# A change to a kernel

A Trainium2 kernel in raw Bass. Each change is traced through the code before it is run; then its result is given, and at the end why.

## The inputs

From the reference program:

~~~python
kernel_name = 'mk_xattn_ffn_d2_seqx_r8_b74d92'
~~~

The reference program's inputs, by name, type and shape:

~~~text
x: float32 [8, 128, 128]
ctx_1024: float32 [8, 128, 128]
L0_xattn_Wq1: float32 [128, 512]
L0_xattn_Wk1: float32 [128, 512]
L0_xattn_Wv1: float32 [128, 512]
L0_xattn_Wq2: float32 [128, 512]
L0_xattn_Wk2: float32 [128, 512]
L0_xattn_Wv2: float32 [128, 512]
L0_xattn_alpha_attn: float32 []
L0_xattn_Wout: float32 [512, 128]
L0_xattn_bout: float32 [128]
L0_ffn_Wg: float32 [128, 8]
L0_ffn_We: float32 [128, 128]
L0_ffn_be: float32 [128]
L1_xattn_Wq: float32 [128, 512]
L1_xattn_Wk: float32 [128, 512]
L1_xattn_Wv: float32 [128, 512]
L1_xattn_Wo: float32 [512, 128]
L1_xattn_bo: float32 [128]
L1_ffn_router_w: float32 [8, 128]
L1_ffn_W1: float32 [8, 128, 512]
L1_ffn_b1: float32 [8, 512]
L1_ffn_W2: float32 [8, 512, 128]
L1_ffn_b2: float32 [8, 128]
~~~

## The kernel

This version passes the check below. Parts that the changes do not touch are left out, as marked.

~~~python
from contextlib import ExitStack
import concourse.bass as bass
from concourse import mybir
ALU = mybir.AluOpType
ACT = mybir.ActivationFunctionType
AX = mybir.AxisListType
F32 = mybir.dt.float32
BF16 = mybir.dt.bfloat16
I32 = mybir.dt.int32
U32 = mybir.dt.uint32
F16 = mybir.dt.float16
EPS = 1e-5
def two_layers(nc, x, ctx_1024, L0_xattn_Wq1, L0_xattn_Wk1, L0_xattn_Wv1, L0_xattn_Wq2, L0_xattn_Wk2,
               L0_xattn_Wv2, L0_xattn_alpha_attn, L0_xattn_Wout, L0_xattn_bout, L0_ffn_Wg, L0_ffn_We,
               L0_ffn_be, L1_xattn_Wq, L1_xattn_Wk, L1_xattn_Wv, L1_xattn_Wo, L1_xattn_bo,
               L1_ffn_router_w, L1_ffn_W1, L1_ffn_b1, L1_ffn_W2, L1_ffn_b2, out):
    NT, P, D = x.shape
    INNER = L0_xattn_Wq1.shape[1]
    DH = 64
    H = INNER // DH
    C = INNER // P
    E = L0_ffn_Wg.shape[1]
    FF = L1_ffn_W1.shape[2]
    FC = FF // P
    T = NT * P
    SCALE = float(DH) ** -0.5
    CAP0 = T // E
    CAP1 = -(-(T * 5) // (E * 4))
    REM = CAP1 - P
    GR = -(-(E - 1) * REM // P)
    ST = E - 1 + GR
    PER = P // REM
    FAR = 2048.0
    ROW = 2 * D
# ... lines 35 to 37 left out
    with ctx:
        def sb(name, shape, dt=F32):
            return ctx.enter_context(nc.sbuf_tensor(name, shape, dt))
        def sems(names):
            return [ctx.enter_context(nc.semaphore(n)) for n in names.split()]
        m0, m1, s_even, s_odd, t_even, t_odd, o_a, o_b = [
            ctx.enter_context(nc.psum_tensor(n, [P, 512], F32))
            for n in ("m0", "m1", "s_even", "s_odd", "t_even", "t_odd", "o_a", "o_b")]
        s_bank, t_bank = (s_even, s_odd), (t_even, t_odd)
        def chunks(bank):
            return bank[:, :].rearrange("p (c n) -> p c n", c=C)
        ident = sb("ident", [P, P])
        ones = sb("ones", [P, P], BF16)
        before = sb("before", [P, P], BF16)
# ... lines 52 to 57 left out
        token = sb("token", [P, 2, NT])
        b20_x = sb("b20_x", [P, NT, D])
        wq1, wk1, wv1, wq2, wk2, wv2, wq, wk, wv = [
            sb(n, [D, INNER]) for n in "wq1 wk1 wv1 wq2 wk2 wv2 wq wk wv".split()]
        wout = sb("wout", [P, C, D])
        wo = sb("wo", [P, C, D])
        we_wg = sb("we_wg", [D, D + E])
        rw_rows = sb("rw_rows", [E, D])
        rw_t = sb("rw_t", [D, E])
        w1 = sb("w1", [D, E, FF])
        w2 = sb("w2", [P, E, FC, D])
        b1_rows = sb("b1_rows", [E * FC, P])
        b1_t = sb("b1_t", [P, E * FC])
        b2_rows = sb("b2_rows", [E, D])
        b2_t = sb("b2_t", [D, E])
        bout_b, be_b, bo_b, b20_b = [sb(n, [P, D]) for n in "bout_b be_b bo_b b20_b".split()]
        alpha = sb("alpha", [P, 4])
        x_in = sb("x_in", [P, D])
        ctx_in = sb("ctx_in", [P, D])
        stat_n, mv_n, rstd_n = sb("stat_n", [P, 6]), sb("mv_n", [P, 2]), sb("rstd_n", [P, 2])
        xn = sb("xn", [P, D])
        xc_t = sb("xc_t", [D, 2, P])
        xb = sb("xb", [P, D])
        q1, k1, q2, k2 = [sb(n, [P, C, P]) for n in "q1 k1 q2 k2".split()]
        v1, v2 = [sb(n, [P, H, DH]) for n in "v1 v2".split()]
        probs = sb("probs", [P, 2, C, P])
        probs_t = sb("probs_t", [P, 2, C, P])
        low = sb("low", [P, 2, C])
        wsum = sb("wsum", [P, 2, C])
        rsum = sb("rsum", [P, 2, C])
        att_at = sb("att_at", [P, C, P])
# ... lines 89 to 122 left out
        s_idx = sb("s_idx", [P, ST], U32)
        prob_row = sb("prob_row", [P, T])
        ahead = sb("ahead", [P, NT, T], BF16)
        ties = sb("ties", [P, NT, P], BF16)
        hid0 = sb("hid0", [P, FC, T])
        acc = sb("acc", [P, NT, D])
        xg = sb("xg", [P, ST, ROW])
        xg_t = sb("xg_t", [D, E - 1, CAP1])
        hid = sb("hid", [P, 2, FC, CAP1])
        y_t = sb("y_t", [D, E - 1, P])
        y_last = sb("y_last", [D, E - 1, REM])
        y_rows = sb("y_rows", [P, ST, D])
        rows_dram = nc.dram_tensor("rows_dram", [T, ROW], F32, kind="Internal").ap()
        x_in_s, ctx_in_s, alpha_in, wq2_in, wk1_in, wv1_in, wq1_in, wk2_in, wv2_in, wv_in = sems(
            "x_in_s ctx_in_s alpha_in wq2_in wk1_in wv1_in wq1_in wk2_in wv2_in wv_in")
        bout_in, small_in, late_a_in, stage_b_in, w1_in, w2_in = sems(
            "bout_in small_in late_a_in stage_b_in w1_in w2_in")
        const_s, alpha_exp, alpha_s, rw_mm, small_s = sems(
            "const_s alpha_exp alpha_s rw_mm small_s")
        n_mv, n_rstd, n_xn, n_mm, n_sb, xb_s = sems(
            "n_mv n_rstd n_xn n_mm n_sb xb_s")
        q2_mm, q2_sb, k1_mm, k1_sb, v1_mm, v1_sb, q1_mm, q1_sb, k2_mm, k2_sb, v2_mm, v2_sb = sems(
            "q2_mm q2_sb k1_mm k1_sb v1_mm v1_sb q1_mm q1_sb k2_mm k2_sb v2_mm v2_sb")
        kl_mm, kl_sb, vl_mm, vl_sb, vl_moved = sems("kl_mm kl_sb vl_mm vl_sb vl_moved")
        d1_mm, d2_mm, dl_mm, d1_low, d2_low, dl_low, d1_exp, d2_exp, dl_exp = sems(
            "d1_mm d2_mm dl_mm d1_low d2_low dl_low d1_exp d2_exp dl_exp")
        d1_rec, d2_rec, dl_rec, d1_w, d2_w, dl_w = sems("d1_rec d2_rec dl_rec d1_w d2_w dl_w")
        d1_tmm, d2_tmm, dl_tmm = sems("d1_tmm d2_tmm dl_tmm")
        d1_tsb = sems("d1_tsb_even d1_tsb_odd")
        d2_tsb = sems("d2_tsb_even d2_tsb_odd")
        dl_tsb = sems("dl_tsb_even dl_tsb_odd")
        oa_mm, oa_sb, x1_mm, x1_s = sems("oa_mm oa_sb x1_mm x1_s")
        def half(n, par):
            return 2 * n - 1 + par
        def both(n):
            return 2 * n
# ... lines 159 to 171 left out
        hid0_mm, hid0_sb, y0_mm, b20_x_s, acc_s, acc_out, xgt_mm, xgt_sb = sems(
            "hid0_mm hid0_sb y0_mm b20_x_s acc_s acc_out xgt_mm xgt_sb")
        xg_in = sems("xg0_in xg1_in xg2_in xg3_in xg4_in xg5_in xg6_in xg7_in xg8_in")
        hid_mm, hid_sb_act, hid_sb_dve, yt_mm, yt_sb, yr_mm, yr_sb, out_s = sems(
            "hid_mm hid_sb_act hid_sb_dve yt_mm yt_sb yr_mm yr_sb out_s")
        block = ctx.enter_context(nc.Block())
        def before_d1(k, c, d2_s, dl_s):
            return (dl_s, k - 1) if c else (d2_s, k)
# ... lines 180 to 182 left out
        GATHER_FOR = [[0, 7], [1], [2], [3], [4, 8], [5], [6]]
        GATHERS = [j for js in GATHER_FOR for j in js]
        ROWS_OF = {1: [0], 2: [1], 3: [2], 4: [3, 7], 5: [4], 6: [5], 7: [6, 8]}
        ROWS = [j for e in range(1, E) for j in ROWS_OF[e]]
        def rows_used(j):
            return (E - 1 - PER) * REM if j == E else P
        def experts_of(j):
            e0 = PER * (j - (E - 1))
            return slice(e0, min(e0 + PER, E - 1))
        @block.sync
        def _(sp):
            sp.dma_start(x_in[:, :], x[0]).then_inc(x_in_s, 16)
            sp.dma_start(wq2[:, :], L0_xattn_Wq2).then_inc(wq2_in, 16)
            sp.dma_start(wk1[:, :], L0_xattn_Wk1).then_inc(wk1_in, 16)
            sp.dma_start(wv1[:, :], L0_xattn_Wv1).then_inc(wv1_in, 16)
            sp.dma_start(wq1[:, :], L0_xattn_Wq1).then_inc(wq1_in, 16)
            sp.dma_start(wk2[:, :], L0_xattn_Wk2).then_inc(wk2_in, 16)
            sp.dma_start(wv[:, :], L1_xattn_Wv).then_inc(wv_in, 16)
            sp.dma_start(wv2[:, :], L0_xattn_Wv2).then_inc(wv2_in, 16)
            sp.dma_start(wk[:, :], L1_xattn_Wk).then_inc(late_a_in, 16)
            sp.dma_start(wout[:, :, :], L0_xattn_Wout.rearrange("(c p) n -> p c n", p=P)).then_inc(late_a_in, 16)
            sp.dma_start(be_b[:, :], L0_ffn_be.rearrange("(a d) -> a d", a=1).broadcast_to([P, D])).then_inc(stage_b_in, 16)
            sp.dma_start(we_wg[:, 0:D], L0_ffn_We).then_inc(stage_b_in, 16)
            sp.dma_start(we_wg[:, D:D + E], L0_ffn_Wg).then_inc(stage_b_in, 16)
            sp.dma_start(bo_b[:, :], L1_xattn_bo.rearrange("(a d) -> a d", a=1).broadcast_to([P, D])).then_inc(stage_b_in, 16)
            sp.dma_start(wq[:, :], L1_xattn_Wq).then_inc(stage_b_in, 16)
            sp.dma_start(wo[:, :, :], L1_xattn_Wo.rearrange("(c p) n -> p c n", p=P)).then_inc(stage_b_in, 16)
            sp.dma_start(b20_b[:, :], L1_ffn_b2[0:1, :].broadcast_to([P, D])).then_inc(w2_in, 16)
            w1_d = L1_ffn_W1.rearrange("e p f -> p e f")
            w2_d = L1_ffn_W2.rearrange("e (c p) n -> p e c n", p=P)
            sp.dma_start(w1[:, 0, :], w1_d[:, 0, :]).then_inc(w1_in, 16)
            sp.dma_start(w2[:, 0, :, :], w2_d[:, 0, :, :]).then_inc(w2_in, 16)
            rows_to = rows_dram.rearrange("(t p) d -> p t d", p=P)
            def next_tile(n):
                sp.wait_ge(n_xn, n)
                sp.wait_ge(xb_s, n)
                sp.dma_start(x_in[:, :], x[bass.ds(n, 1)].rearrange("a p d -> (a p) d")).then_inc(x_in_s, 16)
                sp.wait_ge(n_mm, n)
                sp.dma_start(ctx_in[:, :], ctx_1024[bass.ds(n, 1)].rearrange("a p d -> (a p) d")).then_inc(ctx_in_s, 16)
                sp.dma_start(w1[:, bass.ds(n, 1), :].rearrange("p a f -> p (a f)"),
                             w1_d[:, bass.ds(n, 1), :].rearrange("p a f -> p (a f)")).then_inc(w1_in, 16)
                sp.dma_start(w2[:, bass.ds(n, 1), :, :].rearrange("p a c n -> p (a c) n"),
                             w2_d[:, bass.ds(n, 1), :, :].rearrange("p a c n -> p (a c) n")).then_inc(w2_in, 16)
            next_tile(1)
            next_tile(2)
            with sp.Fori(3, NT) as n:
                next_tile(n)
                sp.wait_ge(x3_all_s, n - 2)
                sp.wait_ge(h_all_s, n - 2)
                sp.dma_start(rows_to[:, bass.ds(n - 3, 1), :].rearrange("p a d -> p (a d)"),
                             rows_all[:, bass.ds(n - 3, 1), :].rearrange("p a d -> p (a d)")).then_inc(rows_stored, 16)
            sp.wait_ge(x3_all_s, NT - 2)
            sp.wait_ge(h_all_s, NT - 2)
            sp.dma_start(rows_to[:, NT - 3, :], rows_all[:, NT - 3, :]).then_inc(rows_stored, 16)
            sp.wait_ge(c_h, NT - 1)
            sp.dma_start(rows_to[:, NT - 2, :], rows_all[:, NT - 2, :]).then_inc(rows_stored, 16)
            sp.wait_ge(c_h, NT)
            sp.dma_start(rows_to[:, NT - 1, :], rows_all[:, NT - 1, :]).then_inc(rows_stored, 16)
            for g in range(2):
                sp.wait_ge(acc_s, g + 1)
                sp.dma_start(out.rearrange("t p d -> p t d")[:, 4 * g:4 * g + 4, :],
                             acc[:, 4 * g:4 * g + 4, :]).then_inc(acc_out, 16)
            sp.wait_ge(acc_out, 32)
        @block.gpsimd
        def _(pool):
            nc.gpsimd.memset(ident[:, :], 0.0).then_inc(const_s, 1)
            nc.gpsimd.memset(ones[:, :], 1.0).then_inc(const_s, 1)
            nc.gpsimd.memset(minus_half[:, :], -0.5).then_inc(const_s, 1)
            nc.gpsimd.memset(eps_col[:, :], EPS).then_inc(const_s, 1)
            pool.wait_ge(const_s, 4)
            nc.gpsimd.affine_select(out=ident[:, :], in_=ident[:, :], compare_op=ALU.not_equal, fill=1.0, base=0,
                                    pattern=[[-1, P]], channel_multiplier=1).then_inc(const_s, 1)
            def rstd(mv, r, mv_s, r_s, n):
                pool.wait_ge(mv_s, both(n))
                nc.gpsimd.tensor_tensor(r[:, 0:1], mv[:, 1:2], eps_col[:, :], ALU.add).then_inc(r_s, 1)
                pool.wait_ge(r_s, both(n) - 1)
                nc.gpsimd.tensor_tensor(r[:, 1:2], r[:, 0:1], minus_half[:, :], ALU.pow).then_inc(r_s, 1)
            def residual(k):
                pool.wait_ge(x_in_s, 16 * (k + 1))
                nc.gpsimd.tensor_tensor(xb[:, :], x_in[:, :], bout_b[:, :], ALU.add).then_inc(xb_s, 1)
            rstd(mv_n, rstd_n, n_mv, n_rstd, 1)
            pool.dma_start(alpha[:, 0:1], L0_xattn_alpha_attn.rearrange("(a b) -> a b", a=1).broadcast_to([P, 1])).then_inc(alpha_in, 16)
            nc.gpsimd.affine_select(out=before[:, :], in_=ones[:, :], compare_op=ALU.is_gt, fill=0.0, base=0,
                                    pattern=[[1, P]], channel_multiplier=-1).then_inc(const_s, 1)
            nc.gpsimd.memset(pick_sum[:, :], 0.0).then_inc(const_s, 1)
            for e in range(E):
                nc.gpsimd.memset(first_first[:, e:e + 1], float(E - e)).then_inc(const_s, 1)
            pool.wait_ge(bout_in, 16)
            residual(0)
            def count_choice(n):
                pool.wait_ge(loc_mm, n)
                nc.gpsimd.tensor_tensor(pick_sum[:, :], pick_sum[:, :], pick[:, :], ALU.add).then_inc(pick_sum_s, 1)
            def x2_and_bias(n, c):
                pool.wait_ge(x2_s, n)
                if c:
                    pool.wait_ge(x3_s, n - 1)
                nc.gpsimd.tensor_tensor(xb2[:, :], x2[:, :], bo_b[:, :], ALU.add).then_inc(xb2_s, 1)
            def move_vl(n, c):
                pool.wait_ge(vl_sb, n)
                if c:
                    pool.wait_ge(ob_mm, n - 1)
                nc.gpsimd.tensor_tensor(pool_carrier[:, :], eps_col[:, :], eps_col[:, :], ALU.add)
                nc.gpsimd.tensor_copy(vl[:, :, :], vl_next[:, :, :]).then_inc(vl_moved, 1)
            def step(k, b, c, nxt):
                nA, nB, nC = k + 1, k, k - 1
# ... lines 288 to 296 left out
                if c:
                    pool.wait_ge(x3_s, nC)
                    nc.gpsimd.tensor_copy(rows_all[:, bass.ds(k - 2, 1), D:2 * D].rearrange("p a d -> p (a d)"),
                                          x3[:, :]).then_inc(x3_all_s, 1)
                if b:
                    move_vl(nB, c)
                if c:
                    pool.wait_ge(c_h, nC)
                    nc.gpsimd.tensor_copy(rows_all[:, bass.ds(k - 2, 1), 0:D].rearrange("p a d -> p (a d)"),
                                          h_c[:, :]).then_inc(h_all_s, 1)
                    pool.wait_ge(ct_sb, nC)
                    nc.gpsimd.tensor_copy(ht_all[:, bass.ts(k - 2, P)], h_ct[:, :]).then_inc(ht_all_s, 1)
                rstd(mv_b, rstd_b, b_mv, b_rstd, nA)
                if nxt:
                    pool.wait_ge(x1_s, nA)
                    residual(k + 1)
            step(0, False, False, True)
# ... lines 314 to 317 left out
            nc.gpsimd.iota(ranks_of[:, :], [[1, CAP1]], base=0, channel_multiplier=0,
                           allow_small_or_imprecise_dtypes=True).then_inc(const_s, 1)
            nc.gpsimd.memset(pick_id[:, :, :, :], 0.0).then_inc(const_s, 1)
            pool.wait_ge(stage_b_in, 96)
            step(1, True, False, True)
            with pool.Fori(2, NT - 1) as k:
# ... lines 324 to 328 left out
            x2_and_bias(NT, True)
            pool.wait_ge(w2_in, 16 * (NT + 1))
            pool.wait_ge(x3_all_s, NT - 2)
            for t in range(NT - 1):
                nc.gpsimd.tensor_tensor(b20_x[:, t, :], rows_all[:, t, D:2 * D], b20_b[:, :], ALU.add).then_inc(b20_x_s, 1)
            rstd(mv_c, rstd_c, c_mv, c_rstd, NT)
            pool.wait_ge(x3_s, NT)
            nc.gpsimd.tensor_tensor(b20_x[:, NT - 1, :], rows_all[:, NT - 1, D:2 * D], b20_b[:, :], ALU.add).then_inc(b20_x_s, 1)
            pool.wait_ge(rows_stored, 16 * NT)
            pool.wait_ge(g_idx_s, 1)
            for j in GATHERS:
                nc.gpsimd.indirect_dma_start(
                    out=xg[:, j, :], out_offset=None,
                    in_=rows_dram, in_offset=bass.IndirectOffsetOnAxis(ap=g_idx[:, j:j + 1], axis=0),
                    bounds_check=T - 1, oob_is_err=False).then_inc(xg_in[j], 16)
            pool.wait_ge(acc_out, 32)
            pool.wait_ge(s_idx_s, 1)
            for i, j in enumerate(ROWS):
                w = rows_used(j)
                pool.wait_ge(yr_sb, i + 1)
                nc.gpsimd.indirect_dma_start(
                    out=out.rearrange("t p d -> (t p) d"),
                    out_offset=bass.IndirectOffsetOnAxis(ap=s_idx[0:w, j:j + 1], axis=0),
                    in_=y_rows[0:w, j, :], in_offset=None, bounds_check=T - 1, oob_is_err=False).then_inc(out_s, 16)
            pool.wait_ge(out_s, 16 * ST)
        @block.scalar
        def _(act):
            act.dma_start(ctx_in[:, :], ctx_1024[0]).then_inc(ctx_in_s, 16)
            act.dma_start(bout_b[:, :], L0_xattn_bout.rearrange("(a d) -> a d", a=1).broadcast_to([P, D])).then_inc(bout_in, 16)
            act.dma_start(rw_rows[:, :], L1_ffn_router_w).then_inc(small_in, 16)
            act.dma_start(b1_rows[:, :], L1_ffn_b1.rearrange("e (c p) -> (e c) p", p=P)).then_inc(small_in, 16)
            act.dma_start(b2_rows[:, :], L1_ffn_b2).then_inc(small_in, 16)
            def out_of_psum(dst, src, mm, done, n):
                act.wait_ge(mm, n)
                nc.scalar.copy(dst, src).then_inc(done, 1)
            def queries(dst, src, mm, done, n):
                act.wait_ge(mm, n)
                nc.scalar.activation(dst, src, ACT.Copy, scale=-SCALE).then_inc(done, 1)
            def exp_half(par, low_s, tmm_before, n_before, done, n):
                act.wait_ge(low_s, half(n, par))
                if not (isinstance(n_before, int) and n_before == 0):
                    act.wait_ge(tmm_before, half(n_before, par))
                for c in range(C):
                    last = nc.scalar.activation(probs[:, par, c, :], chunks(s_bank[par])[:, c, :], ACT.Exp,
                                                bias=low[:, par, c:c + 1], scale=-1.0, accum_out=wsum[:, par, c:c + 1])
                last.then_inc(done, 1)
            def turned(par, tmm, tsb, n):
                act.wait_ge(tmm, half(n, par))
                nc.scalar.copy(probs_t[:, par, :, :], chunks(t_bank[par])).then_inc(tsb[par], 1)
            def by_head(bank):
                return bank[:, :].rearrange("p (h d) -> p h d", h=H)
            act.wait_ge(alpha_in, 16)
            nc.scalar.activation(alpha[:, 1:2], alpha[:, 0:1], ACT.Exp, scale=-1.0).then_inc(alpha_exp, 1)
            def gate_exp(n):
                act.wait_ge(g_less, n)
                nc.scalar.activation(lg[:, 1, :], lg[:, 0, :], ACT.Exp, accum_out=gate[:, 1:2]).then_inc(g_exp, 1)
# ... lines 385 to 427 left out
            def hidden0(u):
                c, t0, t1, bank = HID0[u]
                w = (t1 - t0) * P
                at = c * P if bank is m1 and t0 == NT - 1 else 0
                act.wait_ge(hid0_mm, u + 1 if t0 < NT - 1 else len(HID0))
                nc.scalar.activation(hid0[:, c, t0 * P:t1 * P], bank[:, at:at + w], ACT.Relu,
                                     bias=b1_t[:, c:c + 1]).then_inc(hid0_sb, 1)
# ... lines 435 to 465 left out
            def gathered(g):
                act.wait_ge(xgt_mm, g + 1)
                for i, j in enumerate(GATHER_FOR[g]):
                    src = t_odd[:, i * P:i * P + rows_used(j)]
                    if j < E - 1:
                        last = nc.scalar.copy(xg_t[:, j, 0:P], src)
                    else:
                        last = nc.scalar.copy(xg_t[:, experts_of(j), P:CAP1], src.rearrange("p (e r) -> p e r", r=REM))
                last.then_inc(xgt_sb, 1)
            def hidden(e):
                act.wait_ge(hid_mm, 2 * (e - 1) + 1)
                for c in range(2):
                    last = nc.scalar.activation(hid[:, e % 2, c, :], (m0, s_even)[e % 2][:, c * CAP1:(c + 1) * CAP1],
                                                ACT.Relu, bias=b1_t[:, e * FC + c:e * FC + c + 1])
                last.then_inc(hid_sb_act, 1)
            def expert_out(e):
                act.wait_ge(yt_mm, e)
                nc.scalar.activation(y_t[:, e - 1, :], t_even[:, 0:P], ACT.Identity, bias=b2_t[:, e:e + 1])
                nc.scalar.activation(y_last[:, e - 1, :], t_even[:, P:CAP1], ACT.Identity,
                                     bias=b2_t[:, e:e + 1]).then_inc(yt_sb, 1)
            gathered(0)
            for e in range(1, E):
                hidden(e)
                if e < E - 1:
                    gathered(e)
                if e > 1:
                    expert_out(e - 1)
            expert_out(E - 1)
        @block.vector
        def _(dve):
            V = nc.vector
            def stats(src, stat, mv, mv_s, n):
                V.bn_stats(stat[:, :], src).then_inc(mv_s, 1)
                dve.wait_ge(mv_s, both(n) - 1)
                V.tensor_copy(carrier[:, :], stat[:, 0:1])
                V.bn_aggr(mv[:, :], stat[:, :]).then_inc(mv_s, 1)
            def normed(dst, src, mv, r, r_s, done, n):
                dve.wait_ge(r_s, both(n))
                V.tensor_scalar(dst, src, mv[:, 0:1], r[:, 1:2], ALU.subtract, ALU.mult).then_inc(done, 1)
            def copy(dst, src, mm, done, n):
                dve.wait_ge(mm, n)
                V.tensor_copy(dst, src).then_inc(done, 1)
            def lowest(mm, low_s, exp_before, n_before, n):
                dve.wait_ge(mm, n)
                for par in range(2):
                    if not (isinstance(n_before, int) and n_before == 0):
                        dve.wait_ge(exp_before, half(n_before, par))
                    V.tensor_reduce(low[:, par, :], chunks(s_bank[par]), AX.X, ALU.min).then_inc(low_s, 1)
            def divide(par, exp_s, rec, done, n, by):
                dve.wait_ge(exp_s, half(n, par))
                V.reciprocal(rsum[:, par, :], wsum[:, par, :]).then_inc(rec, 1)
                dve.wait_ge(rec, half(n, par))
                V.scalar_tensor_tensor(out=probs[:, par, :, :], in0=probs[:, par, :, :], scalar=by,
                                       in1=rsum[:, par, :].unsqueeze(2).broadcast_to([P, C, P]),
                                       op0=ALU.mult, op1=ALU.mult).then_inc(done, 1)
# ... lines 521 to 524 left out
            dve.wait_ge(alpha_exp, 1)
            V.tensor_scalar(alpha[:, 1:2], alpha[:, 1:2], 1.0, None, ALU.add).then_inc(alpha_s, 1)
            dve.wait_ge(alpha_s, 1)
            V.reciprocal(alpha[:, 2:3], alpha[:, 1:2]).then_inc(alpha_s, 1)
            dve.wait_ge(alpha_s, 2)
            V.tensor_scalar(alpha[:, 3:4], alpha[:, 2:3], -1.0, 1.0, ALU.mult, ALU.add).then_inc(alpha_s, 1)
            copy(k1[:, :, :], chunks(m1), k1_mm, k1_sb, 1)
            dve.wait_ge(rw_mm, 1)
            V.tensor_copy(rw_t[:, :], o_a[:, 0:E]).then_inc(small_s, 1)
            V.tensor_copy(b1_t[:, :], o_a[:, 64:64 + E * FC]).then_inc(small_s, 1)
            V.tensor_copy(b2_t[:, :], o_a[:, 128:128 + E]).then_inc(small_s, 1)
            def turned_odd(tmm, tsb, n):
                dve.wait_ge(tmm, both(n))
                V.tensor_copy(probs_t[:, 1, :, :], chunks(t_odd)).then_inc(tsb[1], 1)
            def by_head(bank):
                return bank[:, :].rearrange("p (h d) -> p h d", h=H)
            def gate_choice(n, y):
                dve.wait_ge(y_mm, n)
                V.tensor_reduce(gate[:, 0:1], y[:, D:D + E], AX.X, ALU.max).then_inc(g_max, 1)
                dve.wait_ge(g_max, n)
                V.tensor_scalar(lg[:, 0, :], y[:, D:D + E], gate[:, 0:1], None, ALU.subtract).then_inc(g_less, 1)
                V.tensor_tensor(ybe[:, :], y[:, 0:D], be_b[:, :], ALU.add).then_inc(y_s, 1)
                dve.wait_ge(g_less, n)
                V.scalar_tensor_tensor(out=lg[:, 2, :], in0=lg[:, 0, :], scalar=0.0, in1=first_first[:, :],
# ... lines 549 to 552 left out
                dve.wait_ge(pick_sum_s, n - 1)
                V.tensor_scalar(pick[:, :], lg[:, 2, :], gate[:, 3:4], None, ALU.is_equal).then_inc(g_pick, 1)
            def gate_result(n, earlier):
                dve.wait_ge(g_exp, n)
# ... lines 557 to 566 left out
                V.scalar_tensor_tensor(out=x2[:, :], in0=ybe[:, :], scalar=gate[:, 5:6], in1=x1[:, :],
                                       op0=ALU.mult, op1=ALU.add).then_inc(x2_s, 1)
                dve.wait_ge(x2_s, n)
                stats(x2[:, :], stat_2, mv_2, b2_mv, n)
            def step(k, b, c, nxt):
# ... lines 572 to 593 left out
                if c:
                    dve.wait_ge(x3_mm, nC)
                    dve.wait_ge(xb2_s, nC)
                    V.tensor_tensor(x3[:, :], m0[:, 0:D], xb2[:, :], ALU.add).then_inc(x3_s, 1)
                    dve.wait_ge(x3_s, nC)
                    stats(x3[:, :], stat_c, mv_c, c_mv, nC)
# ... lines 600 to 635 left out
            step(NT - 1, True, True, False)
            def per_tile(w, t0, t1):
                return w[:, t0:t1].unsqueeze(2).broadcast_to([P, t1 - t0, E])
            def per_expert(w, t0, t1):
                return w[:, :].unsqueeze(1).broadcast_to([P, t1 - t0, E])
            chain = [0]
            def done(ins, meanwhile=None, t=None):
                chain[0] += 1
                ins.then_inc(f_dve, 1)
                if t is not None:
                    meanwhile(t)
                dve.wait_ge(f_dve, chain[0])
            def probabilities(r, t0, t1, rank=None):
                dve.wait_ge(cl_s, t1)
                done(V.tensor_reduce(r_max[:, t0:t1], lg_all[:, t0:t1, :], AX.X, ALU.max))
                V.tensor_tensor(r_less[:, t0:t1, :], lg_all[:, t0:t1, :], per_tile(r_max, t0, t1), ALU.subtract).then_inc(f_less, 1)
                if rank is not None:
                    before_earlier(rank)
                dve.wait_ge(f_exp, r)
                done(V.tensor_reduce(r_sum[:, t0:t1], r_exp[:, t0:t1, :], AX.X, ALU.add))
                V.reciprocal(r_prob[:, t0:t1], r_sum[:, t0:t1]).then_inc(f_prob, 1)
            def choices(r, t0, t1, rank=None):
                dve.wait_ge(f_less, r)
                done(V.tensor_scalar(r_tmp[:, t0:t1, :], r_less[:, t0:t1, :], 0.0, None, ALU.is_ge), before_later, rank)
                done(V.tensor_tensor(r_mark[:, t0:t1, :], r_tmp[:, t0:t1, :], per_expert(first_first, t0, t1), ALU.mult), tied, rank)
                done(V.tensor_reduce(r_first[:, t0:t1], r_mark[:, t0:t1, :], AX.X, ALU.max))
                V.tensor_tensor(r_pick[:, t0:t1, :], r_mark[:, t0:t1, :], per_tile(r_first, t0, t1), ALU.is_equal).then_inc(f_pick, 1)
                dve.wait_ge(f_pick, r)
                for w in range(2):
                    V.tensor_tensor(pick_id[:, t0:t1, w, 0:E - 1], r_pick[:, t0:t1, 1:E],
                                    token[:, w, t0:t1].unsqueeze(2).broadcast_to([P, t1 - t0, E - 1]),
                                    ALU.mult).then_inc(pick_id_s, 1)
            def before_earlier(t):
                w = (t + 1) * P
                V.tensor_scalar(ahead[:, t, 0:w], prob_row[:, 0:w], r_prob[:, t:t + 1], None, ALU.is_lt)
            def before_later(t):
                if t < NT - 2:
                    w = (t + 1) * P
                    V.tensor_scalar(ahead[:, t, w:T - P], prob_row[:, w:T - P], r_prob[:, t:t + 1], None, ALU.is_le)
            def tied(t):
                V.scalar_tensor_tensor(out=ties[:, t, :], in0=prob_row[:, t * P:(t + 1) * P], scalar=r_prob[:, t:t + 1],
                                       in1=before[:, :], op0=ALU.is_equal, op1=ALU.mult).then_inc(ahead_s, 1)
            def ranks_before(t):
                before_earlier(t)
                before_later(t)
                tied(t)
# ... lines 682 to 685 left out
            dve.wait_ge(xb2_s, NT - 1)
            V.tensor_tensor(rows_all[:, NT - 2, D:2 * D], m0[:, 0:D], xb2[:, :], ALU.add).then_inc(x3_s, 1)
            normed(h_2[:, :], x2[:, :], mv_2, rstd_2, b2_rstd, b2_h, NT)
            dve.wait_ge(x3_s, NT - 1)
# ... lines 690 to 704 left out
            dve.wait_ge(xb2_s, NT)
            V.tensor_tensor(rows_all[:, NT - 1, D:2 * D], m0[:, 0:D], xb2[:, :], ALU.add).then_inc(x3_s, 1)
            dve.wait_ge(x3_s, NT)
            stats(rows_all[:, NT - 1, D:2 * D], stat_c, mv_c, c_mv, NT)
# ... lines 709 to 718 left out
            V.tensor_tensor(ahead[:, 0:NT - 1, T - P:T], prob_row[:, T - P:T].unsqueeze(1).broadcast_to([P, NT - 1, P]),
                            r_prob[:, 0:NT - 1].unsqueeze(2).broadcast_to([P, NT - 1, P]), ALU.is_le).then_inc(ahead_s, 1)
            dve.wait_ge(rank_mm, 1)
            done(V.tensor_tensor(r_tmp[:, :, :], o_a[:, 0:NT * E].rearrange("p (t e) -> p t e", t=NT),
                                 r_pick[:, :, :], ALU.mult))
            done(V.tensor_reduce(r_pos[:, :], r_tmp[:, :, :], AX.X, ALU.add))
            for t in range(NT):
                V.tensor_scalar(at_rank[:, t, :], ranks_of[:, :], r_pos[:, t:t + 1], None, ALU.is_equal).then_inc(at_rank_s, 1)
            dve.wait_ge(idx_mm, 1)
            V.tensor_copy(g_idx[:, :], o_b[:, 0:ST]).then_inc(g_idx_s, 1)
            V.tensor_scalar(s_idx[:, :], o_b[:, ST:2 * ST], FAR, None, ALU.add).then_inc(s_idx_s, 1)
            dve.wait_ge(b20_x_s, NT)
            for g in range(2):
                dve.wait_ge(y0_mm, g + 1)
                V.tensor_tensor(acc[:, 4 * g:4 * g + 4, :], chunks((s_even, s_odd)[g]), b20_x[:, 4 * g:4 * g + 4, :],
                                ALU.add).then_inc(acc_s, 1)
            def hidden(e):
                dve.wait_ge(hid_mm, 2 * (e - 1) + 2)
                for c in range(2):
                    last = V.tensor_scalar(hid[:, e % 2, 2 + c, :], (m1, s_odd)[e % 2][:, c * CAP1:(c + 1) * CAP1],
                                           b1_t[:, e * FC + 2 + c:e * FC + 3 + c], 0.0, ALU.add, ALU.max)
                last.then_inc(hid_sb_dve, 1)
            def rows_out(e):
                for j in ROWS_OF[e]:
                    i, w = ROWS.index(j), rows_used(j)
                    dve.wait_ge(yr_mm, i + 1)
                    V.tensor_tensor(y_rows[0:w, j, :], (o_a, o_b)[i % 2][0:w, 0:D], xg[0:w, j, D:2 * D],
                                    ALU.add).then_inc(yr_sb, 1)
            for e in range(1, E):
                hidden(e)
                if e > 2:
                    rows_out(e - 2)
            rows_out(E - 2)
            rows_out(E - 1)
        @block.tensor
        def _(pe):
            mm = nc.tensor.matmul
            turn = nc.tensor.transpose
            xn_t, c_t = xc_t[:, 0, :], xc_t[:, 1, :]
            def project(bank, w, src, done):
                for c in range(C):
                    last = mm(chunks(bank)[:, c, :], w[:, c * P:(c + 1) * P], src, start=True, stop=True)
                last.then_inc(done, 1)
            def project_rows(bank, w, src, done):
                mm(bank[:, :], src, w[:, :], start=True, stop=True).then_inc(done, 1)
            def scores(q, kk, done):
                for c in range(C):
                    for par in range(2):
                        rows = slice(par * DH, (par + 1) * DH)
                        last = mm(chunks(s_bank[par])[:, c, :], q[rows, c, :], kk[rows, c, :], start=True, stop=True)
                last.then_inc(done, 1)
            def turn_half(par, w, done, n):
                pe.wait_ge(w, half(n, par))
                for c in range(C):
                    last = turn(chunks(t_bank[par])[:, c, :], probs[:, par, c, :], ident[:, :])
                last.then_inc(done, 1)
            def turn_probs(w, copied_before, n_before, done, n):
                for par in range(2):
                    if copied_before is not None:
                        pe.wait_ge(copied_before[par], n_before)
                    turn_half(par, w, done, n)
            def weigh(bank, v, copied, n, fresh, done):
                for par in range(2):
                    pe.wait_ge(copied[par], n)
                for c in range(C):
                    for par in range(2):
                        last = mm(chunks(bank)[par * DH:(par + 1) * DH, c, :], v[:, 2 * c + par, :], probs_t[:, par, c, :],
                                  start=(fresh and c == 0), stop=(done is not None), skip_group_check=True)
                if done is not None:
                    last.then_inc(done, 1)
            def both_copied(tsb, n):
                pe.wait_ge(tsb[0], n)
                pe.wait_ge(tsb[1], n)
            def join_heads(bank, att_t, w, done):
                for c in range(C):
                    last = mm(bank[:, 0:D], att_t[:, c, :], w[:, c, :], start=(c == 0), stop=(c == C - 1))
                last.then_inc(done, 1)
            def turn_next(n):
                pe.wait_ge(ctx_in_s, 16 * n)
                turn(chunks(t_odd)[:, 1, :], ctx_in[:, :], ident[:, :])
                pe.wait_ge(n_xn, n)
                turn(chunks(t_odd)[:, 0, :], xn[:, :], ident[:, :]).then_inc(n_mm, 1)
            def keep_awake(bank, times):
                for _ in range(times):
                    mm(bank[:, :], ones[:, :], ones[:, :].unsqueeze(1).broadcast_to([P, 4, P]), start=True, stop=True)
# ... lines 804 to 807 left out
            def loaded(k, at, s, n=16):
                if isinstance(k, int) and k == at:
                    pe.wait_ge(s, n)
            def step(k, b, c, nxt):
# ... lines 812 to 822 left out
                if b:
                    pe.wait_ge(b_h, nB)
                    turn(o_b[:, 0:P], h_b[:, :], ident[:, :]).then_inc(bt_mm, 1)
                loaded(k, 0, wq1_in)
                project(m1, wq1, xn_t, q1_mm)
                if b:
                    loaded(k, 1, stage_b_in, 96)
                    pe.wait_ge(bt_sb, nB)
                    mm(o_b[:, P:P + D + E], h_bt[:, :], we_wg[:, :], start=True, stop=True).then_inc(y_mm, 1)
                    pe.wait_ge(x1_s, nB)
                loaded(k, 0, wk2_in)
# ... lines 834 to 858 left out
                if b:
                    pe.wait_ge(b2_h, nB)
                    turn(o_b[:, 3 * P:4 * P], h_2[:, :], ident[:, :]).then_inc(b2t_mm, 1)
                loaded(k, 0, wv2_in)
                pe.wait_ge(v1_sb, nA)
# ... lines 864 to 909 left out
            def first_projections(k):
                pe.wait_ge(n_sb, k + 1)
                loaded(k, 0, wq2_in)
                project(m0, wq2, c_t, q2_mm)
                loaded(k, 0, wk1_in)
                if not (isinstance(k, int) and k == 0):
                    pe.wait_ge(kl_sb, k)
                project(m1, wk1, xn_t, k1_mm)
            def count_choices(n, out=o_a[:, 0:E]):
                pe.wait_ge(g_pick, n)
                mm(out, before[:, :], pick[:, :], start=True, stop=False)
                pe.wait_ge(pick_sum_s, n - 1)
                mm(out, ones[:, :], pick_sum[:, :], start=False, stop=True).then_inc(loc_mm, 1)
# ... lines 923 to 933 left out
            def hidden0(u):
                c, t0, t1, bank = HID0[u]
                w = (t1 - t0) * P
                at = c * P if bank is m1 and t0 == NT - 1 else 0
                mm(bank[:, at:at + w], w1[:, 0, c * P:(c + 1) * P], ht_all[:, t0 * P:t1 * P],
                   start=True, stop=True).then_inc(hid0_mm, 1)
            def probability_row(bank, t0, t1):
                for t in range(t0, t1):
                    last = turn(chunks(bank)[:, t - t0, :], r_prob[:, t:t + 1].broadcast_to([P, P]), ident[:, :])
                last.then_inc(row_mm, 1)
            def ranks(t, n, start=False, stop=False):
                return mm(o_a[:, n * E:(n + 1) * E], ahead[:, t, n * P:(n + 1) * P], r_pick[:, t, :],
                          start=start, stop=stop, skip_group_check=True)
            def tied(t, stop=False):
                return mm(o_a[:, t * E:(t + 1) * E], ties[:, t, :], r_pick[:, t, :],
                          start=False, stop=stop, skip_group_check=True)
            def out0(t, bank, done=None):
                for c in range(FC):
                    last = mm(chunks(bank)[:, t % 4, :], hid0[:, c, t * P:(t + 1) * P], w2[:, 0, c, :],
                              start=(c == 0), stop=(c == FC - 1))
                if done is not None:
                    last.then_inc(done, 1)
            pe.wait_ge(d2_tsb[0], NT)
            turn_half(0, dl_w, dl_tmm, NT - 1)
            pe.wait_ge(w1_in, 16 * NT)
            pe.wait_ge(ht_all_s, NT - 2)
            pe.wait_ge(kl_sb, NT)
# ... lines 961 to 964 left out
            pe.wait_ge(dl_tsb[0], NT - 1)
            turn(t_even[:, 0:P], h_b[:, :], ident[:, :]).then_inc(bt_mm, 1)
            pe.wait_ge(d2_tsb[1], NT)
            turn_half(1, dl_w, dl_tmm, NT - 1)
            pe.wait_ge(bt_sb, NT)
            pe.wait_ge(oa_sb, NT)
            mm(o_a[:, 0:D + E], h_bt[:, :], we_wg[:, :], start=True, stop=True).then_inc(y_mm, 1)
            pe.wait_ge(vl_moved, NT - 1)
            weigh(o_b, vl, dl_tsb, NT - 1, True, ob_mm)
# ... lines 974 to 979 left out
            pe.wait_ge(b2_h, NT)
            turn(t_even[:, 0:P], h_2[:, :], ident[:, :]).then_inc(b2t_mm, 1)
            pe.wait_ge(b2t_sb, NT)
            pe.wait_ge(x3_s, NT - 1)
            project(m0, wq, h_2t[:, :], ql_mm)
            pe.wait_ge(c_h, NT - 1)
            pe.wait_ge(dl_tsb[1], NT - 1)
            turn(t_odd[:, 0:P], rows_all[:, NT - 2, 0:D], ident[:, :]).then_inc(ct_mm, 1)
            pe.wait_ge(ct_sb, NT - 1)
            mm(t_even[:, 0:E], ht_all[:, (NT - 2) * P:(NT - 1) * P], rw_t[:, :], start=True, stop=True).then_inc(cl_mm, 1)
            pe.wait_ge(ql_sb, NT)
            pe.wait_ge(kl_sb, NT)
# ... lines 992 to 1010 left out
            weigh(o_b, vl, dl_tsb, NT, True, ob_mm)
            pe.wait_ge(w2_in, 16 * (NT + 1))
            pe.wait_ge(hid0_sb, 6)
            out0(0, s_even)
# ... lines 1015 to 1017 left out
            def ranks_of_tile(t):
                pe.wait_ge(ahead_s, t + 1)
                for n in range(NT - 1):
                    ranks(t, n, start=(t == 0 and n == 0))
                tied(t)
# ... lines 1023 to 1027 left out
            both_copied(dl_tsb, NT)
            turn(t_even[:, 0:P], rows_all[:, NT - 1, 0:D], ident[:, :]).then_inc(ct_mm, 1)
            pe.wait_ge(ct_sb, NT)
            mm(t_odd[:, 0:E], ht_all[:, (NT - 1) * P:T], rw_t[:, :], start=True, stop=True).then_inc(cl_mm, 1)
            ranks_of_tile(3)
            pe.wait_ge(f_prob, 2)
            probability_row(t_even, NT - 1, NT)
            pe.wait_ge(hid0_sb, 8)
            for u in range(8, 12):
                hidden0(u)
            for t in range(4, NT - 1):
                ranks_of_tile(t)
            pe.wait_ge(f_pick, 2)
            pe.wait_ge(ahead_s, NT)
            for n in range(NT):
                ranks(NT - 1, n)
            tied(NT - 1)
            pe.wait_ge(ahead_s, NT + 1)
            for t in range(NT - 1):
                last = ranks(t, NT - 1, stop=(t == NT - 2))
            last.then_inc(rank_mm, 1)
            pe.wait_ge(hid0_sb, 12)
            out0(2, s_even)
            out0(3, s_even, y0_mm)
            ids = o_b[:, 0:2 * ST].rearrange("p (w j) -> p w j", w=2)
            pe.wait_ge(const_s, 11 + E)
            pe.wait_ge(pick_id_s, 4)
            for t in range(NT):
                pe.wait_ge(at_rank_s, t + 1)
                mm(ids[:, :, 0:E - 1], at_rank[:, t, 0:P], pick_id[:, t, :, 0:E - 1],
                   start=(t == 0), stop=(t == NT - 1), skip_group_check=True)
            for t in range(NT):
                for k in range(PER):
                    last = mm(ids[k * REM:(k + 1) * REM, :, E - 1:ST], at_rank[:, t, P:CAP1],
                              pick_id[:, t, :, :].rearrange("p w (g k) -> p w g k", g=GR)[:, :, :, k],
                              start=False, stop=(t == NT - 1), skip_group_check=True)
            last.then_inc(idx_mm, 1)
            for t in range(4, NT):
                out0(t, s_odd, y0_mm if t == NT - 1 else None)
            pe.wait_ge(row_sb, 3)
            pe.wait_ge(cl_s, NT)
            keep_awake(t_even, 6)
            def gathered(g):
                if g:
                    pe.wait_ge(xgt_sb, g)
                for i, j in enumerate(GATHER_FOR[g]):
                    pe.wait_ge(xg_in[j], 16)
                    w = rows_used(j)
                    last = turn(t_odd[:, i * P:i * P + w], xg[0:w, j, 0:D], ident[0:w, 0:w])
                last.then_inc(xgt_mm, 1)
            def hidden(e):
                pe.wait_ge(xgt_sb, e)
                for g in range(2):
                    if g == 1 and e > 2:
                        rows(e - 2)
                    if e > 2:
                        pe.wait_ge((hid_sb_act, hid_sb_dve)[g], e - 2)
                    bank = ((m0, m1), (s_even, s_odd))[e % 2][g]
                    for c in range(2):
                        f = 2 * g + c
                        last = mm(bank[:, c * CAP1:(c + 1) * CAP1], w1[:, e, f * P:(f + 1) * P],
                                  xg_t[:, e - 1, :], start=True, stop=True)
                    last.then_inc(hid_mm, 1)
            def expert_out(e, between=None):
                pe.wait_ge(hid_sb_act, e)
                pe.wait_ge(hid_sb_dve, e)
                if e > 1:
                    pe.wait_ge(yt_sb, e - 1)
                for c in range(FC):
                    if c == 2 and between is not None:
                        between()
                    last = mm(t_even[:, 0:CAP1], w2[:, e, c, :], hid[:, e % 2, c, :],
                              start=(c == 0), stop=(c == FC - 1))
                last.then_inc(yt_mm, 1)
            def rows(e):
                for j in ROWS_OF[e]:
                    i, w = ROWS.index(j), rows_used(j)
                    pe.wait_ge(yt_sb, e)
                    if i >= 2:
                        pe.wait_ge(yr_sb, i - 1)
                    src = y_t[:, j, :] if j < E - 1 else y_last[:, experts_of(j), :].rearrange("p e r -> p (e r)")
                    turn((o_a, o_b)[i % 2][0:w, 0:D], src, ident[:, :]).then_inc(yr_mm, 1)
            gathered(0)
            pe.wait_ge(acc_s, 2)
            pe.wait_ge(s_idx_s, 1)
            hidden(1)
            gathered(1)
            for e in range(2, E):
                hidden(e)
                if e < E - 1:
                    gathered(e)
                expert_out(e - 1)
            expert_out(E - 1, between=lambda: rows(E - 2))
            rows(E - 1)
_INS = ['x', 'ctx_1024', 'L0_xattn_Wq1', 'L0_xattn_Wk1', 'L0_xattn_Wv1', 'L0_xattn_Wq2', 'L0_xattn_Wk2', 'L0_xattn_Wv2',
        'L0_xattn_alpha_attn', 'L0_xattn_Wout', 'L0_xattn_bout', 'L0_ffn_Wg', 'L0_ffn_We', 'L0_ffn_be', 'L1_xattn_Wq',
        'L1_xattn_Wk', 'L1_xattn_Wv', 'L1_xattn_Wo', 'L1_xattn_bo', 'L1_ffn_router_w', 'L1_ffn_W1', 'L1_ffn_b1',
        'L1_ffn_W2', 'L1_ffn_b2']
_OUTS = [((8, 128, 128), 'float32')]
def kernel(**inputs):
    import numpy as _np
    import concourse.bacc as _bacc
    from concourse import mybir as _mybir
    from concourse.bass_utils import run_bass_kernel_spmd as _run
    nc = _bacc.Bacc("TRN2", target_bir_lowering=False, num_devices=1)
    arrays, args = {}, []
    for name in _INS:
        a = _np.ascontiguousarray(inputs[name])
        if a.ndim == 0:
            a = a.reshape(1)
        arrays[f"in_{name}_dram"] = a
        args.append(nc.dram_tensor(f"in_{name}_dram", a.shape, _mybir.dt.from_np(a.dtype), kind="ExternalInput").ap())
    for i, (shape, dtype) in enumerate(_OUTS):
        dt = _mybir.dt.from_np(_np.dtype(dtype))
        args.append(nc.dram_tensor(f"out_{i}_dram", shape, dt, kind="ExternalOutput").ap())
# ... lines 1143 to 1147 left out
~~~

## The check

Each version is built for the chip and then run in the instruction-level simulator with its race detector on. The run must end, and the outputs must be finite and agree with the reference within bounds. A version can fail by a data race, a semaphore race, a deadlock, NaN or inf, wrong values, a read of memory that it has not written, or a refusal by the build. The simulator fills memory that was never written with NaN and refuses most reads of bytes that still belong to an earlier tile.

## Change 1, to the kernel above

~~~diff
--- before.py
+++ after.py
@@ -70,7 +70,7 @@
         b1_t = sb("b1_t", [P, E * FC])
         b2_rows = sb("b2_rows", [E, D])
         b2_t = sb("b2_t", [D, E])
-        bout_b, be_b, bo_b, b20_b = [sb(n, [P, D]) for n in "bout_b be_b bo_b b20_b".split()]
+        bout_b, be_b, bo_b, b20_b, b27_b = [sb(n, [P, D]) for n in "bout_b be_b bo_b b20_b b27_b".split()]
         alpha = sb("alpha", [P, 4])
         x_in = sb("x_in", [P, D])
         ctx_in = sb("ctx_in", [P, D])
@@ -135,8 +135,8 @@
         rows_dram = nc.dram_tensor("rows_dram", [T, ROW], F32, kind="Internal").ap()
         x_in_s, ctx_in_s, alpha_in, wq2_in, wk1_in, wv1_in, wq1_in, wk2_in, wv2_in, wv_in = sems(
             "x_in_s ctx_in_s alpha_in wq2_in wk1_in wv1_in wq1_in wk2_in wv2_in wv_in")
-        bout_in, small_in, late_a_in, stage_b_in, w1_in, w2_in = sems(
-            "bout_in small_in late_a_in stage_b_in w1_in w2_in")
+        bout_in, small_in, late_a_in, stage_b_in, w1_in, w2_in, b27_in, b27_x_s = sems(
+            "bout_in small_in late_a_in stage_b_in w1_in w2_in b27_in b27_x_s")
         const_s, alpha_exp, alpha_s, rw_mm, small_s = sems(
             "const_s alpha_exp alpha_s rw_mm small_s")
         n_mv, n_rstd, n_xn, n_mm, n_sb, xb_s = sems(
@@ -208,6 +208,7 @@
             sp.dma_start(wq[:, :], L1_xattn_Wq).then_inc(stage_b_in, 16)
             sp.dma_start(wo[:, :, :], L1_xattn_Wo.rearrange("(c p) n -> p c n", p=P)).then_inc(stage_b_in, 16)
             sp.dma_start(b20_b[:, :], L1_ffn_b2[0:1, :].broadcast_to([P, D])).then_inc(w2_in, 16)
+            sp.dma_start(b27_b[:, :], L1_ffn_b2[E - 1:E, :].broadcast_to([P, D])).then_inc(b27_in, 16)
             w1_d = L1_ffn_W1.rearrange("e p f -> p e f")
             w2_d = L1_ffn_W2.rearrange("e (c p) n -> p e c n", p=P)
             sp.dma_start(w1[:, 0, :], w1_d[:, 0, :]).then_inc(w1_in, 16)
@@ -490,7 +491,6 @@
                     gathered(e)
                 if e > 1:
                     expert_out(e - 1)
-            expert_out(E - 1)
         @block.vector
         def _(dve):
             V = nc.vector
@@ -742,13 +742,21 @@
                 for j in ROWS_OF[e]:
                     i, w = ROWS.index(j), rows_used(j)
                     dve.wait_ge(yr_mm, i + 1)
-                    V.tensor_tensor(y_rows[0:w, j, :], (o_a, o_b)[i % 2][0:w, 0:D], xg[0:w, j, D:2 * D],
-                                    ALU.add).then_inc(yr_sb, 1)
+                    bank = m0 if j == E - 2 else o_b if j == E else (o_a, o_b)[i % 2]
+                    V.tensor_tensor(y_rows[0:w, j, :], bank[0:w, 0:D], xg[0:w, j, D:2 * D], ALU.add).then_inc(yr_sb, 1)
             for e in range(1, E):
                 hidden(e)
                 if e > 2:
                     rows_out(e - 2)
+                if e == E - 2:
+                    dve.wait_ge(b27_in, 16)
+                    for j, r0 in ((E - 2, 0), (E, (E - 2 - PER) * REM)):
+                        dve.wait_ge(xg_in[j], 16)
+                        w = rows_used(j)
+                        V.tensor_tensor(xg[r0:w, j, D:2 * D], xg[r0:w, j, D:2 * D], b27_b[r0:w, :],
+                                        ALU.add).then_inc(b27_x_s, 1)
             rows_out(E - 2)
+            dve.wait_ge(b27_x_s, 2)
             rows_out(E - 1)
         @block.tensor
         def _(pe):
@@ -1048,7 +1056,6 @@
             last.then_inc(rank_mm, 1)
             pe.wait_ge(hid0_sb, 12)
             out0(2, s_even)
-            out0(3, s_even, y0_mm)
             ids = o_b[:, 0:2 * ST].rearrange("p (w j) -> p w j", w=2)
             pe.wait_ge(const_s, 11 + E)
             pe.wait_ge(pick_id_s, 4)
@@ -1062,6 +1069,7 @@
                               pick_id[:, t, :, :].rearrange("p w (g k) -> p w g k", g=GR)[:, :, :, k],
                               start=False, stop=(t == NT - 1), skip_group_check=True)
             last.then_inc(idx_mm, 1)
+            out0(3, s_even, y0_mm)
             for t in range(4, NT):
                 out0(t, s_odd, y0_mm if t == NT - 1 else None)
             pe.wait_ge(row_sb, 3)
@@ -1078,8 +1086,6 @@
             def hidden(e):
                 pe.wait_ge(xgt_sb, e)
                 for g in range(2):
-                    if g == 1 and e > 2:
-                        rows(e - 2)
                     if e > 2:
                         pe.wait_ge((hid_sb_act, hid_sb_dve)[g], e - 2)
                     bank = ((m0, m1), (s_even, s_odd))[e % 2][g]
@@ -1088,14 +1094,12 @@
                         last = mm(bank[:, c * CAP1:(c + 1) * CAP1], w1[:, e, f * P:(f + 1) * P],
                                   xg_t[:, e - 1, :], start=True, stop=True)
                     last.then_inc(hid_mm, 1)
-            def expert_out(e, between=None):
+            def expert_out(e):
                 pe.wait_ge(hid_sb_act, e)
                 pe.wait_ge(hid_sb_dve, e)
                 if e > 1:
                     pe.wait_ge(yt_sb, e - 1)
                 for c in range(FC):
-                    if c == 2 and between is not None:
-                        between()
                     last = mm(t_even[:, 0:CAP1], w2[:, e, c, :], hid[:, e % 2, c, :],
                               start=(c == 0), stop=(c == FC - 1))
                 last.then_inc(yt_mm, 1)
@@ -1114,11 +1118,26 @@
             gathered(1)
             for e in range(2, E):
                 hidden(e)
+                if e > 2:
+                    rows(e - 2)
                 if e < E - 1:
                     gathered(e)
                 expert_out(e - 1)
-            expert_out(E - 1, between=lambda: rows(E - 2))
-            rows(E - 1)
+            pe.wait_ge(hid_sb_act, E - 1)
+            pe.wait_ge(hid_sb_dve, E - 1)
+            def last_rows(out, t0, t1, c):
+                return mm(out, hid[:, (E - 1) % 2, c, t0:t1], w2[:, E - 1, c, :], start=(c == 0), stop=(c == FC - 1))
+            for c in range(FC):
+                if c == 2:
+                    rows(E - 2)
+                last = last_rows(m0[:, 0:D], 0, P, c)
+            last.then_inc(yr_mm, 1)
+            others = (E - 2 - PER) * REM
+            pe.wait_ge(yr_sb, ROWS.index(E) - 1)
+            turn(o_b[0:others, 0:D], y_last[:, PER:E - 2, :].rearrange("p e r -> p (e r)"), ident[:, :])
+            for c in range(FC):
+                last = last_rows(o_b[others:others + REM, 0:D], P, CAP1, c)
+            last.then_inc(yr_mm, 1)
 _INS = ['x', 'ctx_1024', 'L0_xattn_Wq1', 'L0_xattn_Wk1', 'L0_xattn_Wv1', 'L0_xattn_Wq2', 'L0_xattn_Wk2', 'L0_xattn_Wv2',
         'L0_xattn_alpha_attn', 'L0_xattn_Wout', 'L0_xattn_bout', 'L0_ffn_Wg', 'L0_ffn_We', 'L0_ffn_be', 'L1_xattn_Wq',
         'L1_xattn_Wk', 'L1_xattn_Wv', 'L1_xattn_Wo', 'L1_xattn_bo', 'L1_ffn_router_w', 'L1_ffn_W1', 'L1_ffn_b1',
~~~

### Trace

1. The hunks, in order.
- SBUF: new `b27_b`, [128,128] F32, 512 bytes per partition.
- Semaphores: new `b27_in` and `b27_x_s`.
- SP: one more broadcast load, row `E - 1` of `L1_ffn_b2` into `b27_b`, incrementing `b27_in`.
- ACT: the final `expert_out(E - 1)` goes, so `yt_sb` ends one lower.
- DVE: `rows_out` picks m0 for j = E-2 and o_b for j = E. Two adds into `xg[..., D:2 * D]` appear at e = E-2, and a wait on `b27_x_s` comes before the last rows.
- PE: `out0(3, s_even, y0_mm)` moves behind the `ids` matmuls.
- PE: `rows(e - 2)` leaves the middle of `hidden` and follows it. `between` leaves `expert_out`.
- PE: the last expert is computed directly in row layout into m0 and `o_b[64:96]`. A transpose fills `o_b[0:64]`.

2. Constants. The output is (8,128,128), so NT=8, P=128, D=128, T=1024. `GATHER_FOR` and `xg0_in..xg8_in` fit E=8. Then CAP1 = ceil(5120/32) = 160, REM = 32, GR = 2, ST = 9, PER = 4. `hidden` handles two chunks each on ACT and DVE, so FC = 4. ROWS = [0,1,2,3,7,4,5,6,8], so j=5 is i=6, j=6 is i=7 and j=8 is i=8. `rows_used(8)` = 96 and `experts_of(8)` = 4:7.

3. Who writes `b27_b`? The SP load fills all 128 partitions before `b27_in` reaches 16, and DVE has `dve.wait_ge(b27_in, 16)`. A DMA counts 16 once all its data has landed, and this semaphore has only one DMA. The source form is that of `b20_b` with a different row. Growth is 512 bytes. The printed lists use about a hundred semaphores. The names in lines 159 to 171 are left out, but two more give no sign of overflow.

4. Does moving `out0(3)` disturb s_even or the `y0_mm` count? `out0(2)` finishes chunk 2. The `ids` matmuls write o_b. `out0(3)` then starts chunk 3 of s_even; its first matmul clears bits only, and chunks 0 to 2 need no further accumulation. `y0_mm` becomes 1 after t=3 and 2 after t=7, as DVE expects. DVE waits `idx_mm` first and reads o_b while PE writes s_even, a different bank. Its operand `hid0` is still behind `pe.wait_ge(hid0_sb, 12)`. PE reuses s_even in `hidden(1)` only after `acc_s` 2. Nothing breaks.

5. Does the moved `rows(e - 2)` make a wait cycle? Take e=3. PE issues `hidden(3)`, then `rows(1)` waits `yt_sb >= 1`; ACT reaches `expert_out(1)` in its e=2 trip, after `gathered(2)`, whose transposes PE issued at e=2. At e=6, `rows(4)` has i=3 and i=4, needing `yr_sb` 2 and 3; DVE gave 3 in its e=5 trip from `yr_mm` 3. DVE's `hidden(6)` needs `hid_mm` 12, already issued ahead of `rows(4)`. At e=7, `rows(5)` waits `yt_sb` 5 and `yr_sb` 4; ACT's `expert_out(5)` is in its e=6 trip. No cycle.

6. Are hid buffers safe? ACT's write for e waits `hid_mm` 2(e-1)+1, and PE issues that matmul after `expert_out(e-2)`. Matmuls complete in program order, so the old reads of `hid[:, e % 2]` are over. The DVE half waits for a still later count.

7. Is m0 free for the last expert? Its last users are `hidden(6)` on PE and ACT's read of it, counted in `hid_sb_act` 6. PE now waits `hid_sb_act` 7 and `hid_sb_dve` 7. Those also cover all four chunks of `hid[:, 1]`. `hidden(7)` used s_even and s_odd. The w2 slice for e=7 is covered by the earlier `pe.wait_ge(w2_in, 16 * (NT + 1))`.

8. Shapes: lhsT `hid[:, 1, c, 0:128]` is [ff 128, token 128] and the moving operand `w2[:, 7, c, :]` is [ff 128, 128]. The output is tokens by D, which matches `y_rows`. Start at c=0 and stop at c=3. Between c=1 and c=2, `rows(6)` transposes into o_a (i=6, even), another bank, so m0's written bits survive. It waits `yt_sb` 6, which the remaining ACT trip e=7 delivers, and `yr_sb` 5, which covers the o_a reader i=4.

9. Is o_b free? Its last row was i=5, counted by `yr_sb` 6. PE waits `ROWS.index(E) - 1` = 7. DVE reaches 7 through i=6 after `yr_mm` 7, which `rows(6)` has already given. DVE may also stand at its `b27_in` and `xg_in` waits before that, but these come from SP and Pool work that needs nothing later from DVE or PE. There is no deadlock.

10. What does o_b hold? `y_last[:, 4:6, :]` is experts 5 and 6, 64 columns, transposed to rows 0:64; both are complete at `yt_sb` 6. The new matmuls write `o_b[64:96]` from `hid[:, 1, c, 128:160]`, M=32 at partition 64, a legal column tile. The Trainium skill's PSUM page limits the clearing of written bits to the 32-partition quadrants written, so rows 0:64 are not involved, and the group starts cleanly in quadrant 2. `rows_out` reads 0:96, all written. `y_last[:, 6]` is never written now; its only reader would have been 4:7, which is gone.

11. Is the bias added exactly once? For j=6 all 128 rows belong to expert 7 and `r0` = 0. For j=8, `r0` = (8-2-4)*32 = 64 and w = 96, exactly the expert 7 rows; rows 0:64 already got their bias from ACT. No Relu or other step is missing, since expert outputs are linear.

12. Do the in-place adds race? They wait `xg_in[6]` and `xg_in[8]` at 16. PE transposes read columns 0:D, while the adds touch D:2D. Both inputs start in the same quadrant (0, or 2 for the second). `rows_out(7)` reads them behind `b27_x_s >= 2`, and both increments come from DVE itself. For rows 6 and 8, `yr_mm` is 8 after m0 and 9 after o_b, matching i+1. DVE reads m0 while PE writes o_b: separate banks. `V.tensor_tensor` takes one PSUM input.

13. Output side: the Pool scatter waits `yr_sb` 8 then 9 and keeps w = 128 and 96, unchanged. Nobody waits for `yt_sb` 7 or `yt_mm` 7 any more, since `rows(E - 1)` and `expert_out(E - 1)` are both removed.

14. Weighing: no fault was found. The riskiest new access is the mixed fill of o_b, closed by `pe.wait_ge(yr_sb, ROWS.index(E) - 1)` and by `yr_mm` 9 before DVE reads. The forecast is a pass, with small doubt left for omitted lines and builder checks.

Verdict before the run: it passes the check (chance of passing: 91 in 100).

### Result

The version passed the check.

## Why change 1 passed

A near version failed with a data race:

~~~text
RaceCondition: Serialization hazard (Pool instruction with Q7 core 4 reading SBUF partitions 64-79 then Pool instruction with Q7 core 0 reading SBUF partitions 64-79): the earlier instruction completes at semaphore $254 >= 64 and engine Pool has only waited for $254 >= 0 when the current instruction issues; two Q7 cores both reading, or both writing, the same 16 SBUF partitions at the same time can corrupt data and hang the Pool engine (seen on trn2 hardware). Make the Pool engine wait for the earlier instruction's completion before it issues the current one.
Earlier instruction:
[cut]
~~~

From that version to this one:

~~~diff
--- before.py
+++ after.py
@@ -347,11 +347,4 @@
             for i, j in enumerate(ROWS):
                 w = rows_used(j)
-                if i == 4:
-                    pool.wait_ge(b27_in, 16)
-                    for jb, r0 in ((E - 2, 0), (E, (E - 2 - PER) * REM)):
-                        pool.wait_ge(xg_in[jb], 16)
-                        r1 = rows_used(jb)
-                        nc.gpsimd.tensor_tensor(xg[r0:r1, jb, D:2 * D], xg[r0:r1, jb, D:2 * D], b27_b[r0:r1, :],
-                                                ALU.add).then_inc(b27_x_s, 1)
                 pool.wait_ge(yr_sb, i + 1)
                 nc.gpsimd.indirect_dma_start(
@@ -756,4 +749,11 @@
                 if e > 2:
                     rows_out(e - 2)
+                if e == E - 2:
+                    dve.wait_ge(b27_in, 16)
+                    for j, r0 in ((E - 2, 0), (E, (E - 2 - PER) * REM)):
+                        dve.wait_ge(xg_in[j], 16)
+                        w = rows_used(j)
+                        V.tensor_tensor(xg[r0:w, j, D:2 * D], xg[r0:w, j, D:2 * D], b27_b[r0:w, :],
+                                        ALU.add).then_inc(b27_x_s, 1)
             rows_out(E - 2)
             dve.wait_ge(b27_x_s, 2)
~~~

The result most easily breaks at the two bias adds into `xg[r0:w, j, D:2 * D]`. With E = 8 they cover partitions 0 to 127 for j = 6 and 64 to 95 for j = 8.

The near version issued them from Pool at i = 4. Cores count from the operand's start partition, so in the add starting at 64, core 0 reads 64-79. In an instruction starting at 0, core 4 reads them.

The earlier instruction's text is cut. Its `$254 >= 64` is likely `out_s` after four scatters of 16, so the pair is likely the scatter at i = 3, with `s_idx[0:w, j:j + 1]`, and the j = 8 add. Pool waits on `out_s` only at the end, which fits `>= 0`. The j = 6 add, starting at 0, had no completion wait before the j = 8 add either; that pair's own report was not run.

Here `V.tensor_tensor` does both adds on DVE, so no Pool add starts at 64. `dve.wait_ge(b27_in, 16)` and `dve.wait_ge(xg_in[j], 16)` order their inputs, and `dve.wait_ge(b27_x_s, 2)` orders them before `rows_out(E - 1)`. The o_b refill is held by `pe.wait_ge(yr_sb, ROWS.index(E) - 1)`, a count of 7, past the last o_b reader at 6.

On a chip. No chip run of this version is shown, and a pass in the simulator leaves that open.

The trace in hindsight. The forecast was right. Steps 9, 10 and 12 decided it: o_b is refilled only after `yr_sb` 7, its rows 0 to 95 are all written, and the adds stand behind `b27_in` and `xg_in` and ahead of `b27_x_s` 2. The trace did not ask which engine may safely run an add starting at partition 64, though it recorded that start and that DVE runs it. The pass settles, for the simulator, the doubts about omitted lines and builder checks, including the semaphore total in step 3, which rested partly on names left out.

To carry over. When a change adds compute on a partition slice with a nonzero start, check its engine: on Pool, recount the Q7 cores from that start against earlier Pool instructions, scatters included, whose completion has not been waited for.
